# A change to a kernel

A Trainium2 kernel in raw Bass. Each change is traced through the code before it is run; then its result is given, and at the end why.

## The inputs

From the reference program:

~~~python
kernel_name = 'mk_recurrent_d2_jaxref_r4_2cc86b'
~~~

The reference program's inputs, by name, type and shape:

~~~text
L0_attn_hidden: float32 [8, 512, 256]
L0_attn_W_in: float32 [1024, 256]
L0_attn_conv_w: float32 [512, 1, 4]
L0_attn_conv_b: float32 [512]
L0_attn_Wx: float32 [96, 512]
L0_attn_Wdt: float32 [512, 64]
L0_attn_bdt: float32 [512]
L0_attn_A_log: float32 [512, 16]
L0_attn_D: float32 [512]
L0_attn_conv_w_b: float32 [512, 1, 4]
L0_attn_conv_b_b: float32 [512]
L0_attn_Wx_b: float32 [96, 512]
L0_attn_Wdt_b: float32 [512, 64]
L0_attn_bdt_b: float32 [512]
L0_attn_A_b_log: float32 [512, 16]
L0_attn_D_b: float32 [512]
L0_attn_W_out: float32 [256, 512]
L0_ffn_Wr: float32 [8, 256]
L0_ffn_br: float32 [8]
L0_ffn_Wl1: float32 [8, 256, 1024]
L0_ffn_bl1: float32 [8, 1024]
L0_ffn_Wl2: float32 [8, 512, 256]
L0_ffn_bl2: float32 [8, 256]
L0_ffn_biases_N: float32 [8]
L1_attn_ln1_g: float32 [256]
L1_attn_ln1_b: float32 [256]
L1_attn_wq: float32 [256, 256]
L1_attn_wk: float32 [256, 256]
L1_attn_wv: float32 [256, 256]
L1_attn_wo: float32 [256, 256]
L1_attn_ln2_g: float32 [256]
L1_attn_ln2_b: float32 [256]
L1_attn_cms_w1: float32 [3, 256, 1024]
L1_attn_cms_b1: float32 [3, 1024]
L1_attn_cms_w2: float32 [3, 1024, 256]
L1_attn_cms_b2: float32 [3, 256]
L1_ffn_W: float32 [256, 256]
L1_ffn_b: float32 [256]
L1_ffn_V_r: float32 [256, 32]
L1_ffn_C: float32 [256, 32]
~~~

## The kernel

This version passes the check below. Parts that the changes do not touch are left out, as marked.

~~~python
import concourse.bass as bass
from concourse import mybir
from contextlib import ExitStack
P = 128
NB, L, DM = 8, 512, 256
DI, NS, R, KC = 512, 16, 64, 4
NE, HE = 8, 512
NH, HD = 16, 16
LV, HID = 3, 1024
RX = R + 2 * NS
RC = 32
NC = L // P
TC = NB * NC
KD = DM // P
DB = DI // P
HB = HE // P
SEG = L + 1
EPS = 1e-5
RING = 2
HS = 4
TPB = -(-(2 * TC + NE - 1) // (NB * RING)) * RING
T0 = (TPB + 1) // 2
NT = TPB * (NB - 1) + T0
assert NT >= 2 * TC + NE - 1
CW = 0
CB = CW + 2 * DB * KC
BD = CB + 2 * DB
SD = BD + 2 * DB
AL = SD + 2 * DB
# ... lines 30 to 35 left out
class Chain:
    def __init__(self, eng, sem, base=0):
        self.eng, self.sem, self.base, self.n = eng, sem, base, 0
    def mark(self, ins):
        self.n += 1
        ins.then_inc(self.sem, 1)
    def link(self, ins):
        self.mark(ins)
        self.eng.wait_ge(self.sem, self.base + self.n)
def apart(eng, sem):
    eng.sem_inc(sem, 1)
def bass_mamba_moe_then_linear_attention_mlp(nc, x, w_inT, w_xT, w_dtT, w_outT, cols0, rows0, w_rT, wl1, bl1c, wl2, bl2,
# ... lines 48 to 51 left out
    ALU = mybir.AluOpType
    ACT = mybir.ActivationFunctionType
    AX = mybir.AxisListType.X
    def scratch(name, shape):
        return nc.dram_tensor(name, shape, f32, kind="Internal").ap()
# ... lines 57 to 64 left out
    with ctx:
        def sb(name, shape, dt=f32, where=ctx):
            return where.enter_context(nc.sbuf_tensor(name, shape, dt))
        def sem(name):
            return ctx.enter_context(nc.semaphore(name))
        bank = [ctx.enter_context(nc.psum_tensor(f"bank{i}", [P, 512], f32)) for i in range(8)]
# ... lines 71 to 76 left out
        def s0(name, shape, dt=f32):
            return sb(name, shape, dt, lay0)
# ... lines 79 to 82 left out
        cols = s0("cols", [P, NCOL0])
        held = s0("held", [P, TC * DM])
        xa = held[:, :].rearrange("p (c d) -> p c d", d=DM)
        def part(at, n, inner):
            return held[:, at:at + n].rearrange("p (k m) -> p k m", m=inner)
        N_W1, N_W2, N_YA = KD * 2 * HE, HB * DM, NC * DI
        assert RING * (N_W1 + N_W2) + N_YA <= TC * DM
        w_sem = sem("weights_in")
        N_W = 6
        placed, zeroed, grouped = sem("placed"), sem("zeroed"), sem("grouped")
        layR = ExitStack()
        with layR:
            def sr(name, shape, dt=f32):
                return sb(name, shape, dt, layR)
# ... lines 97 to 125 left out
            def _(sp):
# ... lines 127 to 139 left out
                sp.dma_start(w_in[:, :, :], w_inT.rearrange("(k p) m -> p k m", p=P)).then_inc(w_sem, 16)
                sp.dma_start(cols[:, :], cols0).then_inc(w_sem, 16)
                for d in range(2):
                    sp.dma_start(w_x[:, d, :, :], w_xT[d].rearrange("(k p) m -> p k m", p=P)).then_inc(w_sem, 16)
# ... lines 144 to 149 left out
            def _(pool):
                def step(ins):
                    count[0] += 1
                    ins.then_inc(g0, 1)
                    pool.wait_ge(g0, count[0])
                count = [0]
# ... lines 156 to 166 left out
            def _(act):
                for b in range(NB):
                    act.wait_ge(var0, b + 1)
                    nc.scalar.activation(sd[:, NC * b:NC * (b + 1)], rs[:, NC * b:NC * (b + 1)], ACT.Sqrt).then_inc(std0, 1)
                    for k in range(KD):
                        act.wait_ge(aT_ps, KD * b + k + 1)
                        if b >= 2 and k == 0:
                            act.wait_ge(aT_outs[b % 2], 16 * (b // 2))
                        nc.scalar.activation(xaT[b % 2][:, k, :], bank[2 * (b % 2) + k][:, :], ACT.Copy).then_inc(aT_ready, 1)
                act.wait_ge(shift, 1)
                nc.scalar.activation(ex[:, :, :], ex[:, :, :], ACT.Exp).then_inc(exped, 1)
            @blockR.vector
            def _(dve):
                ch = Chain(dve, v0)
                def tt(o, a, c, op):
                    ch.link(nc.vector.tensor_tensor(o, a, c, op))
                for b in range(NB):
# ... lines 184 to 190 left out
                    ch.link(last)
                    nc.vector.tensor_scalar(rs[:, cs[0]:cs[-1] + 1], mv[:, cs[0]:cs[-1] + 1, 1], EPS, None, ALU.add).then_inc(var0, 1)
                    dve.wait_ge(std0, b + 1)
                    ch.link(nc.vector.reciprocal(rs[:, cs[0]:cs[-1] + 1], sd[:, cs[0]:cs[-1] + 1]))
# ... lines 195 to 202 left out
                def over_chunks(row):
                    return row.rearrange("p (c e) -> p c e", c=1).broadcast_to(whole)
# ... lines 205 to 216 left out
                tt(m1[:, :, :], over_chunks(iota_e[:, :]), idxf[:, :, 1:2].broadcast_to(whole), ALU.is_equal)
                nc.vector.tensor_tensor(ms[:, :, :], m0[:, :, :], m1[:, :, :], ALU.add).then_inc(chosen, 1)
                dve.wait_ge(cnt_ps, 1)
                totals = bank[6][:, 0:TC * NE].rearrange("p (c e) -> p c e", e=NE)
# ... lines 221 to 243 left out
                ch.link(nc.vector.reduce_sum(ownf[:, :, :], own[:, :, :], axis=AX))
                ch.link(nc.vector.tensor_scalar(owner[:, :], ownf[:, :, 0], float(NE - 1), None, ALU.min))
                dve.wait_ge(exped, 1)
                ch.link(nc.vector.reduce_sum(red[:, :, :], ex[:, :, :], axis=AX))
                ch.link(nc.vector.reciprocal(red[:, :, :], red[:, :, :]))
                tt(ex[:, :, :], ex[:, :, :], red[:, :, :].broadcast_to(whole), ALU.mult)
                tt(tmp[:, :, :], ex[:, :, :], ms[:, :, :], ALU.mult)
                ch.link(nc.vector.reduce_sum(red[:, :, :], tmp[:, :, :], axis=AX))
                ch.link(nc.vector.reciprocal(red[:, :, :], red[:, :, :]))
                tt(ex[:, :, :], ex[:, :, :], red[:, :, :].broadcast_to(whole), ALU.mult)
                for k, m in enumerate((m0, m1)):
                    tt(tmp[:, :, :], m[:, :, :], ex[:, :, :], ALU.mult)
                    ch.link(nc.vector.reduce_sum(share[:, k, :].rearrange("p (c a) -> p c a", a=1), tmp[:, :, :], axis=AX))
            @blockR.tensor
            def _(pe):
                pe.wait_ge(g0, 7)
                pe.wait_ge(wr_in, 32)
                def scores(b):
                    for c in range(NC):
                        for k in range(KD):
                            last = nc.tensor.matmul(bank[7][:, (NC * b + c) * NE:(NC * b + c + 1) * NE],
                                                    xaT[b % 2][:, k, c * P:(c + 1) * P], w_r[:, k, :],
                                                    start=(k == 0), stop=(k == KD - 1))
                    return last
                for b in range(NB):
                    pe.wait_ge(xa_ready, b + 1)
                    for k in range(KD):
                        for c in range(NC):
                            last = nc.tensor.transpose(bank[2 * (b % 2) + k][:, c * P:(c + 1) * P],
                                                       xa[:, NC * b + c, k * P:(k + 1) * P], ident[:, :])
                        last.then_inc(aT_ps, 1)
                    pe.wait_ge(aT_ready, KD * (b + 1))
                    last = scores(b)
                last.then_inc(sc_ps, 1)
                pe.wait_ge(chosen, 1)
                flat = ms[:, :, :].rearrange("p c e -> p (c e)")
                nc.tensor.matmul(bank[5][:, 0:TC * NE], before[:, :], flat, start=True, stop=True)
                nc.tensor.matmul(bank[6][:, 0:TC * NE], ones[:, :], flat, start=True, stop=True).then_inc(cnt_ps, 1)
        with lay0:
            one_row = s0("one_row", [1, P])
            xnT = s0("xnT", [P, KD, L])
            xpad = s0("xpad", [P, DB, L + 2 * (KC - 1)])
            zs = s0("zs", [P, DB, L])
            xc = [s0(f"xc{i}", [P, DB, L]) for i in range(2)]
            dt = [s0(f"dt{i}", [P, DB, L]) for i in range(2)]
            u = [s0(f"u{i}", [P, DB, L]) for i in range(2)]
            xdT = s0("xdT", [R + 2 * NS, L])
            ct = [s0(f"ct{i}", [P, NC, NS]) for i in range(2)]
            bb = [s0(f"bb{i}", [P, 2, L]) for i in range(2)]
            dA = [s0(f"dA{i}", [P, DB, SEG]) for i in range(2)]
            hs = [s0(f"hs{i}", [P, DB, SEG]) for i in range(HS)]
            yacc = part(RING * (N_W1 + N_W2), N_YA, DI)
            ysum = s0("ysum", [P, DB, L])
            so = s0("so", [P, NC, DM])
            w1 = [part(i * N_W1, N_W1, 2 * HE) for i in range(RING)]
            w2 = [part(RING * N_W1 + i * N_W2, N_W2, DM) for i in range(RING)]
            b1 = [s0(f"b1_{i}", [P, 2 * HB]) for i in range(RING)]
            b2 = [s0(f"b2_{i}", [1, DM]) for i in range(RING)]
            xg = [s0(f"xg{i}", [P, DM]) for i in range(RING)]
            yg = [s0(f"yg{i}", [P, DM]) for i in range(RING)]
            xgT = s0("xgT", [P, KD, P])
            sa = s0("sa", [P, HB, P])
            hE = s0("hE", [P, HB, P])
            setup_v, setup_g, setup_a = sem("setup_v"), sem("setup_g"), sem("setup_a")
            xnT_in, p_ps, p_used = sem("xnT_in"), sem("prep_ps"), sem("prep_used")
            conv_chain, conv_done, xc_ready = sem("conv_chain"), sem("conv_done"), sem("xc_ready")
            b_stored, bb_in = sem("b_stored"), [sem("bb_in0"), sem("bb_in1")]
            a_chain, sp_done, dt_sum, u_ready = sem("a_chain"), sem("sp_done"), sem("dt_sum"), sem("u_ready")
            dA_ready, dBu_ready, scan_done = sem("dA_ready"), sem("dBu_ready"), sem("scan_done")
            hT_ready, hT_used, yb_ps = sem("hT_ready"), sem("hT_used"), sem("yb_ps")
            y_read, y_chain, y_ready, o_ps, so_ready, so_stored = (sem(n) for n in ("y_read", "y_chain", "y_ready", "o_ps", "so_ready", "so_stored"))
            e_in = [sem(f"expert_in{i}") for i in range(RING)]
            y_st = [sem(f"yg_stored{i}") for i in range(RING)]
            xgT_ps, xgT_ready, ab_ps, sa_ready, hE_ready, l2_ps, yg_ready = (
                sem(n) for n in ("xgT_ps", "xgT_ready", "ab_ps", "sa_ready", "hE_ready", "l2_ps", "yg_ready"))
            PREP = {n: [] for n in range(NS)}
            for k in range(DB):
                PREP[k].append(("proj", k))
                PREP[min(1 + k, 3)].append(("conv", k))
                PREP[6 + k].append(("dt", k))
            PREP[4] += [("gate z", 0)] + [("silu", k) for k in range(DB)]
            PREP[5].append(("xd", 0))
            PREP[9] += [("soft", 0), ("c", 0)]
            USE = {"proj": 0, "xd": 4, "dt": 5, "c": 9}
            def tile_pieces(d, none):
                out = {n: [] for n in range(NS)}
                for i in range(0 if none else T0 if d == 0 else TPB - T0):
                    for at, piece in enumerate(("x", "up", "gate", "down")):
                        out[3 * i + at].append((piece, i + d * T0))
                return out
            def units(b, last):
                for d in range(2):
                    yield d, 2 * b + d, tile_pieces(d, last and d == 1), not (last and d == 1)
            def batches(eng, body):
                body(0, False)
                with eng.Fori(0, NB - 2) as b:
                    body(b + 1, False)
                body(NB - 1, True)
            def later(number):
                return not (isinstance(number, int) and number == 0)
            block = lay0.enter_context(nc.Block())
            @block.sync
            def _(sp):
                def load_tile(t, i):
                    r = i % RING
                    e = sp.value_load(owner[0:1, bass.ds(t, 1)], min_val=0, max_val=NE - 1)
                    sp.dma_start(xg[r][:, :], xg_dram[bass.ds(t * P, P), :]).then_inc(e_in[r], 16)
                    sp.dma_start(w1[r][:, :, :], wl1[e].rearrange("(k p) h -> p k h", p=P)).then_inc(e_in[r], 16)
                    sp.dma_start(w2[r][:, :, :], wl2[e].rearrange("(k p) d -> p k d", p=P)).then_inc(e_in[r], 16)
                    sp.dma_start(b1[r][:, :], bl1c[e]).then_inc(e_in[r], 16)
                    sp.dma_start(b2[r][:, :], bl2[bass.ds(e, 1), :]).then_inc(e_in[r], 16)
                def load_pair(d, p):
                    sp.dma_start(bb[p % 2][:, :, :], b_dram[d, 2 * p:2 * p + 2, :].partition_broadcast(P)).then_inc(bb_in[p % 2], 16)
                def store_b(d, unit):
                    sp.wait_ge(p_used, 10 * unit + USE["xd"] + 1)
                    sp.dma_start(b_dram[d], xdT[R:R + NS, :]).then_inc(b_stored, 16)
                    sp.wait_ge(b_stored, 16 * (unit + 1))
                    apart(sp, idle)
                sp.dma_start(xnT[:, :, :], xnT_dram[0]).then_inc(xnT_in, 16)
                sp.sem_inc(so_stored, 16)
                for q in y_st:
                    sp.sem_inc(q, 16)
                store_b(0, 0)
                for p in range(2):
                    load_pair(0, p)
                sp.wait_ge(grouped, 16 * 2 * TC)
                for i in range(RING):
                    load_tile(i, i)
                sp.wait_ge(dBu_ready, 2)
                load_pair(0, 2)
                def body(b, last):
                    for d, unit, tiles, more in units(b, last):
                        for n in range(NS):
                            if n == 4 and d == 0 and later(b):
                                sp.wait_ge(so_ready, 2 * b)
                                sp.dma_start(s_dram[b - 1], so[:, :, :]).then_inc(so_stored, 16)
                            if n == 4 and d == 0 and not last:
                                sp.wait_ge(p_used, 10 * (unit + 1) + DB)
                                sp.dma_start(xnT[:, :, :], xnT_dram[b + 1]).then_inc(xnT_in, 16)
                            if n == 8 and more:
                                store_b(1 - d, unit + 1)
                            for piece, i in tiles[n]:
                                if piece == "down":
                                    t = TPB * b + i
                                    sp.wait_ge(yg_ready, t + 2)
                                    sp.dma_start(yg_dram[bass.ds(t * P, P), :], yg[i % RING][:, :]).then_inc(y_st[i % RING], 16)
                                    if not (last and i + RING >= T0):
                                        load_tile(t + RING, i)
                            if n % 2 == 0:
                                p = n // 2 + 3
                                if p < NS // 2 or more:
                                    sp.wait_ge(dBu_ready, NS * unit + n + 4)
                                    load_pair(d if p < NS // 2 else 1 - d, p % (NS // 2))
                batches(sp, body)
                sp.wait_ge(so_ready, 2 * NB)
# ... lines 399 to 403 left out
            def _(pool):
# ... lines 405 to 409 left out
                for c in range(TC):
                    for k in range(2):
                        nc.gpsimd.indirect_dma_start(
                            out=xg_dram, out_offset=bass.IndirectOffsetOnAxis(slot[:, k, c:c + 1], 0),
                            in_=xa[:, c, :], in_offset=None).then_inc(grouped, 16)
                def soft(d, unit, quarter):
                    h = slice(quarter % 2 * DB // 2, (quarter % 2 + 1) * DB // 2)
                    if quarter == 0:
                        pool.wait_ge(sp_done, unit + 1)
                    if quarter < 2:
                        nc.gpsimd.tensor_tensor(dt[d][:, h, :], dt[d][:, h, :], u[d][:, h, :], ALU.add).then_inc(dt_sum, 1)
                    else:
                        pool.wait_ge(dt_sum, 2 * unit + 2)
                        nc.gpsimd.tensor_tensor(u[d][:, h, :], dt[d][:, h, :], xc[d][:, h, :], ALU.mult).then_inc(u_ready, 1)
                def state(d, unit, n):
                    step = NS * unit + n
                    if n == 0:
                        pool.wait_ge(u_ready, 2 * unit + 2)
                    if n % 2 == 0:
                        pool.wait_ge(bb_in[n // 2 % 2], 16 * (4 * unit + n // 4 + 1))
                    if later(unit) or n >= HS:
                        pool.wait_ge(hT_ready, NC * (step - HS + 1))
                    row = bb[n // 2 % 2][:, n % 2:n % 2 + 1, :].broadcast_to([P, DB, L])
                    nc.gpsimd.tensor_tensor(hs[n % HS][:, :, 1:], u[d][:, :, :], row, ALU.mult).then_inc(dBu_ready, 1)
                def body(b, last):
                    for d, unit, _, more in units(b, last):
                        for n in range(NS):
                            state(d, unit, n)
                            if n >= NS - 2 and more:
                                for quarter in (0, 1) if n == NS - 2 else (2, 3):
                                    soft(1 - d, unit + 1, quarter)
                for quarter in range(4):
                    soft(0, 0, quarter)
                batches(pool, body)
            @block.scalar
            def _(act):
                act.wait_ge(w_sem, 16 * N_W)
                a_cols = cols[:, AL:AL + 2 * DB * NS]
                nc.scalar.activation(a_cols, a_cols, ACT.Exp).then_inc(setup_a, 1)
                act.sem_inc(yg_ready, 1)
                def output(b, h, at):
                    act.wait_ge(o_ps, 2 * b + h + 1)
                    nc.scalar.activation(so[:, 2 * h:2 * h + 2, :], bank[at][:, :].rearrange("p (c d) -> p c d", d=DM), ACT.Copy)\
                      .then_inc(so_ready, 1)
                def prepare(what, k, d, unit, b=0, first=False):
                    use = 10 * unit + USE.get(what, 0) + k
                    if what in USE:
                        act.wait_ge(p_ps, use + 1)
                    if what == "proj" and d == 1 and k == 0 and later(b):
                        act.wait_ge(y_ready, b)
                    if what == "proj":
                        if d == 0:
                            nc.scalar.activation(xpad[:, k, KC - 1:KC - 1 + L], bank[7][:, :], ACT.Copy).then_inc(p_used, 1)
                        else:
                            nc.scalar.activation(zs[:, k, :], bank[7][:, :], ACT.Copy).then_inc(p_used, 1)
                    elif what == "gate z":
                        if d == 1:
                            act.wait_ge(p_used, 10 * unit + DB)
                            nc.scalar.activation(zs[:, :, :], zs[:, :, :], ACT.Silu)
                    elif what == "silu":
                        act.wait_ge(conv_done, DB * unit + k + 1)
                        nc.scalar.activation(xc[d][:, k, :], u[d][:, k, :], ACT.Silu,
                                             bias=cols[:, CB + DB * d + k:CB + DB * d + k + 1]).then_inc(xc_ready, 1)
                    elif what == "xd":
                        if not first:
                            act.wait_ge(b_stored, 16 * unit)
                        nc.scalar.activation(xdT[:, :], bank[7][0:R + 2 * NS, :], ACT.Copy).then_inc(p_used, 1)
                    elif what == "c":
                        turned_c = bank[7][:, 0:NC * RX].rearrange("p (c n) -> p c n", n=RX)[:, :, R + NS:]
                        nc.scalar.activation(ct[d][:, :, :], turned_c, ACT.Copy)\
                          .then_inc(p_used, 1)
                    elif what == "dt":
                        bias = cols[:, BD + DB * d + k:BD + DB * d + k + 1]
                        nc.scalar.activation(dt[d][:, k, :], bank[7][:, :], ACT.Relu, bias=bias)
                        nc.scalar.activation(u[d][:, k, :], bank[7][:, :], ACT.Abs, bias=bias).then_inc(p_used, 1)
                        act.wait_ge(p_used, use + 1)
                        nc.scalar.activation(u[d][:, k, :], u[d][:, k, :], ACT.Exp, scale=-1.0).then_inc(a_chain, 1)
                    elif what == "soft":
                        act.wait_ge(a_chain, DB * unit + DB)
                        nc.scalar.activation(u[d][:, :, :], u[d][:, :, :], ACT.Ln, bias=1.0).then_inc(sp_done, 1)
                def state(d, unit, n):
                    step = NS * unit + n
                    if n == 0:
                        act.wait_ge(dt_sum, 2 * unit + 2)
                    act.wait_ge(scan_done, step + 1)
                    for k in range(DB):
                        at = AL + (d * DB + k) * NS + n
                        last = nc.scalar.activation(dA[n % 2][:, k, 1:], dt[d][:, k, :], ACT.Exp, scale=cols[:, at:at + 1])
                    last.then_inc(dA_ready, 1)
                def tile(piece, b, i):
                    t, r = TPB * b + i, i % RING
                    if piece == "x":
                        act.wait_ge(xgT_ps, t + 1)
                        nc.scalar.activation(xgT[:, :, :], bank[6][:, 0:DM].rearrange("p (k t) -> p k t", t=P), ACT.Copy)\
                          .then_inc(xgT_ready, 1)
                    elif piece == "up":
                        act.wait_ge(ab_ps, t + 1)
                        for m in range(HB):
                            last = nc.scalar.activation(sa[:, m, :], bank[4][:, m * P:(m + 1) * P], ACT.Silu, bias=b1[r][:, m:m + 1])
                        last.then_inc(sa_ready, 1)
                    elif piece == "down":
                        act.wait_ge(l2_ps, t + 1)
                        act.wait_ge(y_st[r], 16 * (TPB // RING * b + i // RING + 1))
                        nc.scalar.activation(yg[r][:, :], bank[5][:, 0:DM], ACT.Copy).then_inc(yg_ready, 1)
                def body(b, last):
                    for d, unit, tiles, more in units(b, last):
                        for n in range(NS):
                            if n + 3 < NS:
                                state(d, unit, n + 3)
                            elif more:
                                state(1 - d, unit + 1, n + 3 - NS)
                            for piece, i in sorted(tiles[n], key=lambda p: p[0] == "x"):
                                tile(piece, b, i)
                            if more:
                                for what, k in PREP[n]:
                                    prepare(what, k, 1 - d, unit + 1, b)
                            if d == 0 and n in (1, 2) and later(b):
                                if n == 1:
                                    act.wait_ge(so_stored, 16 * b)
                                output(b - 1, n - 1, 6)
                for n in range(NS):
                    for what, k in PREP[n]:
                        prepare(what, k, 0, 0, 0, True)
                act.wait_ge(setup_v, 1)
                for n in range(3):
                    state(0, 0, n)
                batches(act, body)
                act.wait_ge(so_stored, 16 * NB)
                for h in range(2):
                    output(NB - 1, h, h)
            @block.vector
            def _(dve):
                for i in range(2):
                    nc.vector.memset(dA[i][:, :, 0:1], 0.0).then_inc(scan_done, 1)
                nc.vector.memset(xpad[:, :, 0:KC - 1], 0.0).then_inc(hT_used, 1)
                nc.vector.memset(xpad[:, :, KC - 1 + L:], 0.0).then_inc(hT_used, 1)
                dve.sem_inc(hT_used, NC - 2)
                dve.wait_ge(hT_used, NC)
                dve.wait_ge(w_sem, 16 * N_W)
                dve.wait_ge(setup_a, 1)
                a_cols = cols[:, AL:AL + 2 * DB * NS]
                nc.vector.tensor_scalar(a_cols, a_cols, -1.0, None, ALU.mult).then_inc(setup_v, 1)
                def conv(k, d, unit):
                    if d == 0:
                        dve.wait_ge(p_used, 10 * unit + k + 1)
                    ch = Chain(dve, conv_chain, (DB * unit + k) * (KC - 1))
                    for t in range(KC):
                        at = t if d == 0 else 2 * (KC - 1) - t
                        tap = cols[:, CW + (d * DB + k) * KC + t:CW + (d * DB + k) * KC + t + 1]
                        src = xpad[:, k, at:at + L]
                        if t == 0:
                            ch.link(nc.vector.tensor_scalar(u[d][:, k, :], src, tap, None, ALU.mult))
                        else:
                            ins = nc.vector.scalar_tensor_tensor(out=u[d][:, k, :], in0=src, scalar=tap, in1=u[d][:, k, :],
                                                                 op0=ALU.mult, op1=ALU.add)
                            if t < KC - 1:
                                ch.link(ins)
                    ins.then_inc(conv_done, 1)
                def scan(d, unit, n):
                    step = NS * unit + n
                    dve.wait_ge(dA_ready, step + 1)
                    dve.wait_ge(dBu_ready, step + 1)
                    h, decay = (t[:, :, :].rearrange("p k l -> p (k l)") for t in (hs[n % HS], dA[n % 2]))
                    if d == 1:
                        h, decay = h[:, ::-1], decay[:, ::-1]
                    dve.wait_ge(scan_done, step + 2)
                    nc.vector.tensor_tensor_scan(h, decay, h, 0.0, ALU.mult, ALU.add).then_inc(scan_done, 1)
                def weigh(d, unit, n):
                    step = NS * unit + n
                    if n == 0:
                        dve.wait_ge(p_used, 10 * unit + USE["c"] + 1)
                    for c in range(NC):
                        dve.wait_ge(hT_ready, 4 * step + c + 1)
                        if c == 0:
                            dve.wait_ge(hT_used, 4 * step + 4)
                        if n == 0:
                            ins = nc.vector.tensor_scalar(yacc[:, c, :], bank[c][:, :], ct[d][:, c, n:n + 1], None, ALU.mult)
                        else:
                            ins = nc.vector.scalar_tensor_tensor(out=yacc[:, c, :], in0=bank[c][:, :], scalar=ct[d][:, c, n:n + 1],
                                                                 in1=yacc[:, c, :], op0=ALU.mult, op1=ALU.add)
                        ins.then_inc(hT_used, 1)
                def gate(b, i):
                    t, r = TPB * b + i, i % RING
                    dve.wait_ge(sa_ready, t + 1)
                    for m in range(HB):
                        last = nc.vector.scalar_tensor_tensor(out=hE[:, m, :], in0=bank[5][:, m * P:(m + 1) * P],
                                                              scalar=b1[r][:, HB + m:HB + m + 1], in1=sa[:, m, :],
                                                              op0=ALU.add, op1=ALU.mult)
                    last.then_inc(hE_ready, 1)
                def finish(d, unit, b):
                    dst = ysum if d == 0 else xc[1]
                    if d == 0 and later(b):
                        dve.wait_ge(o_ps, 2 * b)
                    for k in range(DB):
                        dve.wait_ge(yb_ps, DB * unit + k + 1)
                        last = nc.vector.scalar_tensor_tensor(
                            out=dst[:, k, :], in0=xc[d][:, k, :], scalar=cols[:, SD + DB * d + k:SD + DB * d + k + 1],
                            in1=bank[k][:, :], op0=ALU.mult, op1=ALU.add)
                    last.then_inc(y_read, 1)
                    if d == 0:
                        return
                    dve.wait_ge(y_read, unit + 1)
                    Chain(dve, y_chain, b).link(nc.vector.tensor_tensor(ysum[:, :, :], ysum[:, :, :], xc[1][:, :, :], ALU.add))
                    nc.vector.scalar_tensor_tensor(out=ysum[:, :, :], in0=ysum[:, :, :], scalar=0.5, in1=zs[:, :, :],
                                                   op0=ALU.mult, op1=ALU.mult).then_inc(y_ready, 1)
                def body(b, last):
                    for d, unit, tiles, more in units(b, last):
                        for n in range(NS):
# ... lines 618 to 625 left out
                            if more:
                                for what, k in PREP[n]:
                                    if what == "conv":
                                        conv(k, 1 - d, unit + 1)
                        finish(d, unit, b)
                for k in range(DB):
# ... lines 632 to 637 left out
            def _(pe):
                mm = nc.tensor.matmul
                pe.wait_ge(w_sem, 16 * N_W)
                pe.wait_ge(setup_g, HS + 1)
                def prepare(what, k, d, unit, b, first=False):
                    if what not in USE:
                        return
                    use = 10 * unit + USE[what] + k
                    if what == "proj":
                        if k == 0 and d == 0:
                            pe.wait_ge(xnT_in, 16 * (b + 1))
                        if not (first and k == 0):
                            pe.wait_ge(p_used, use)
                        at = (d * DB + k) * P
                        for j in range(KD):
                            last = mm(bank[7][:, :], w_in[:, j, at:at + P], xnT[:, j, :], start=(j == 0), stop=(j == KD - 1))
                    elif what == "xd":
                        pe.wait_ge(xc_ready, DB * unit + DB)
                        pe.wait_ge(p_used, use)
                        for j in range(DB):
                            last = mm(bank[7][0:R + 2 * NS, :], w_x[:, d, j, :], xc[d][:, j, :], start=(j == 0), stop=(j == DB - 1))
                    elif what == "c":
                        pe.wait_ge(p_used, use)
                        for c in range(NC):
                            last = nc.tensor.transpose(bank[7][:, c * RX:(c + 1) * RX], xdT[:, c * P:(c + 1) * P], ident[0:RX, 0:RX])
                    elif what == "dt":
                        pe.wait_ge(p_used, use)
                        last = mm(bank[7][:, :], w_dt[:, d, k * P:(k + 1) * P], xdT[0:R, :], start=True, stop=True)
                    last.then_inc(p_ps, 1)
                def output(h, at):
                    for c in range(2 * h, 2 * h + 2):
                        for k in range(DB):
                            last = mm(bank[at][:, DM * (c % 2):DM * (c % 2 + 1)], ysum[:, k, c * P:(c + 1) * P],
                                      w_out[:, k, :], start=(k == 0), stop=(k == DB - 1))
                    last.then_inc(o_ps, 1)
                def turn(unit, n):
                    step = NS * unit + n
                    pe.wait_ge(scan_done, step + 3)
                    for c in range(NC):
                        pe.wait_ge(hT_used, 4 * step + c + 1)
                        for k in range(DB):
                            last = nc.tensor.transpose(bank[c][:, k * P:(k + 1) * P], hs[n % HS][:, k, 1 + c * P:1 + (c + 1) * P],
                                                       ident[:, :])
                        last.then_inc(hT_ready, 1)
# ... lines 682 to 703 left out
                def body(b, last_batch):
                    for d, unit, tiles, more in units(b, last_batch):
# ... lines 706 to 721 left out
                        for k in range(DB):
                            if k == 0:
                                pe.wait_ge(hT_used, 4 * NS * (unit + 1) + 4)
                            for c in range(NC):
                                last = nc.tensor.transpose(bank[k][:, c * P:(c + 1) * P], yacc[:, c, k * P:(k + 1) * P], ident[:, :])
# ... lines 727 to 735 left out
        with lay1:
            def s1(name, shape, dt=f32):
                return sb(name, shape, dt, lay1)
            HM = HID // P
# ... lines 740 to 789 left out
            N_WA, N_WC = 7, 2
            BESIDE = {n: [] for n in range(LV * HM)}
# ... lines 792 to 802 left out
            def beside(stage1, stage2, a, m):
                for n in range(LV * HM):
                    if m is not None:
                        stage2(m, n // HM, n % HM)
                    if a is not None:
                        for piece, c in BESIDE[n]:
                            stage1(a, piece, c)
            def all_batches(eng, run):
                run(0, None)
                with eng.Fori(0, NB - 1) as i:
                    run(i + 1, i)
                run(None, NB - 1)
            block1 = lay1.enter_context(nc.Block())
            @block1.sync
            def _(sp):
                def load(b):
                    sp.dma_start(xin[:, :, :], x_v[b]).then_inc(xs_in, 16)
                    sp.dma_start(s_in[:, :, :], s_dram[b]).then_inc(xs_in, 16)
                def store(b):
                    sp.wait_ge(o_ready, b + 1)
                    sp.dma_start(out_v[b], ot[:, :, :]).then_inc(o_stored, 16)
                sp.sem_inc(o_stored, 16)
                load(0)
                for dst, src in ((wqkv_sb, wqkv), (wo_sb, wo), (wf_sb, w_fT), (vr_sb, v_r)):
                    sp.dma_start(dst[:, :, :], src.rearrange("(k p) m -> p k m", p=P)).then_inc(wa_sem, 16)
                sp.dma_start(cf_sb[:, :], c_fT).then_inc(wa_sem, 16)
                sp.dma_start(cols_sb[:, :], cols1).then_inc(wa_sem, 16)
                sp.dma_start(rows_sb[:, :, :], rows1.partition_broadcast(P)).then_inc(wa_sem, 16)
                sp.wait_ge(y_in, 16 * 2 * NC)
                for dst, src in ((cms1_sb, cms1), (cms2_sb, cms2)):
                    sp.dma_start(dst[:, :, :, :], src.rearrange("l (k p) m -> p l k m", p=P)).then_inc(wc_sem, 16)
                sp.wait_ge(head_read, 1)
                load(1)
# ... lines 836 to 843 left out
            def _(pool):
                def step(ins):
                    count[0] += 1
                    ins.then_inc(set1_g, 1)
                    pool.wait_ge(set1_g, count[0])
                def gather(b):
                    nc.gpsimd.tensor_copy(cur[:, :, :], slot[:, :, bass.ds(NC * b, NC)]).then_inc(cur_ready, 1)
                    pool.wait_ge(cur_ready, b + 1)
                    apart(pool, idle)
                    for c in range(NC):
                        for k, dst in enumerate((ya, yb)):
                            nc.gpsimd.indirect_dma_start(
                                out=dst[:, c, :], out_offset=None, in_=yg_dram,
                                in_offset=bass.IndirectOffsetOnAxis(cur[:, k, c:c + 1], 0)).then_inc(y_in, 16)
# ... lines 858 to 880 left out
            def _(act):
                act.wait_ge(wa_sem, 16 * N_WA)
                def col(i):
                    return cols_sb[:, i:i + 1]
                def stage1(a, piece, c):
                    if piece == "moe":
                        act.wait_ge(moe_sum, a + 1)
                        nc.scalar.activation(th[:, :, :], xh[:, :, :], ACT.Tanh, scale=0.5).then_inc(moe_tanh, 1)
                    elif piece.startswith("norm"):
                        act.wait_ge(var1, 3 * a + int(piece[4:]) + 1)
                        nc.scalar.activation(sd1[:, :], rs1[:, :], ACT.Sqrt).then_inc(std1, 1)
                    elif piece == "x":
# ... lines 893 to 896 left out
                        for k in range(KD):
                            act.wait_ge(bT_ps, 4 * a + KD + k + 1)
                            nc.scalar.activation(xmT[:, k, :], bank[2 + k][:, :], ACT.Copy).then_inc(bT_ready, 1)
                    elif piece == "q":
                        for k in range(KD):
                            act.wait_ge(qk_ps, 4 * a + k + 1)
                            nc.scalar.activation(qT[:, k, :], bank[k][:, :], ACT.Copy).then_inc(q_ready, 1)
                    elif piece == "k":
                        for k in range(KD):
# ... lines 906 to 911 left out
                    elif piece == "f":
                        act.wait_ge(f_ps, a + 1)
                        nc.scalar.activation(fT[:, :], bank[0][0:RC, :], ACT.Copy).then_inc(f_ready, 1)
                    elif piece == "silu":
                        act.wait_ge(g_sum, a + 1)
                        nc.scalar.activation(th[:, :, :], gt[:, :, :], ACT.Tanh, scale=0.5).then_inc(g_tanh, 1)
                    elif piece == "state":
                        act.wait_ge(y_ps, NC * a + c + 1)
                        nc.scalar.activation(yt[:, c, :], bank[2][:, 0:DM], ACT.Copy).then_inc(yt_ready, 1)
                    elif piece == "yT":
                        for k in range(KD):
                            act.wait_ge(yT_ps, KD * a + k + 1)
                            nc.scalar.activation(yT[:, k, :], bank[k][:, :], ACT.Copy).then_inc(yT_ready, 1)
                    elif piece == "t2":
                        for k in range(KD):
# ... lines 927 to 929 left out
                def stage2(m, lv, h):
                    act.wait_ge(h_ps, HM * LV * m + HM * lv + h + 1)
                    nc.scalar.activation(gl[h % 2][:, :], bank[4 + h % 2][:, :], ACT.Gelu_apprx_tanh, bias=col(C1 + HM * lv + h))\
                      .then_inc(gl_ready, 1)
                    if h == HM - 1 and lv < LV - 1:
                        for k in range(KD):
                            act.wait_ge(l_ps, 2 * LV * m + 2 * lv + k + 1)
                            nc.scalar.activation(mT[lv + 1][:, k, :], bank[6 + k][:, :], ACT.Identity, bias=col(C2 + KD * lv + k))\
                              .then_inc(l_ready, 1)
                all_batches(act, lambda a, m: beside(stage1, stage2, a, m))
            @block1.vector
            def _(dve):
                dve.wait_ge(wa_sem, 16 * N_WA)
                dve.sem_inc(l_used, 1)
                def norm_head(src, ch):
                    for c in range(NC):
                        last = nc.vector.bn_stats(st1[:, c, :], src[:, c, :])
                    ch.link(last)
                    apart(dve, idle)
                    for c in range(NC):
                        last = nc.vector.bn_aggr(mv1[:, c, :], st1[:, c, :])
                    ch.link(last)
                    nc.vector.tensor_scalar(rs1[:, :], mv1[:, :, 1], EPS, None, ALU.add).then_inc(var1, 1)
                def norm_tail(dst, src, a, nth, ch):
                    dve.wait_ge(std1, 3 * a + nth + 1)
                    ch.link(nc.vector.reciprocal(rs1[:, :], sd1[:, :]))
                    for c in range(NC):
                        last = nc.vector.tensor_scalar(dst[:, c, :], src[:, c, :], mv1[:, c, 0:1], rs1[:, c:c + 1],
                                                       ALU.subtract, ALU.mult)
                    return last
                def pair(h):
                    return slice(2 * h, 2 * h + 2)
                def wide(i):
                    return bank[i][:, :].rearrange("p (c d) -> p c d", d=DM)
                def stage1(a, piece, c, ch):
                    if piece == "moe":
# ... lines 966 to 977 left out
                        ch.link(nc.vector.scalar_tensor_tensor(out=xh[:, :, :], in0=xh[:, :, :], scalar=0.5, in1=s_in[:, :, :],
                                                               op0=ALU.mult, op1=ALU.mult))
                        nc.vector.tensor_tensor(x1s[:, :, :], xin[:, :, :], xh[:, :, :], ALU.add).then_inc(head_read, 1)
                        dve.wait_ge(head_read, a + 1)
                        apart(dve, idle)
# ... lines 983 to 998 left out
                    elif piece in ("first", "intra", "state"):
# ... lines 1000 to 1004 left out
                        if piece == "state":
                            dve.wait_ge(m_ps, (NC - 1) * a + nxt)
                            nc.vector.tensor_tensor(Ms[:, :, :], bank[3][:, 0:DM].rearrange("p (k m) -> p k m", m=P), hmask[:, :, :],
                                                    ALU.mult).then_inc(m_ready, 1)
                        for r in rs:
                            dve.wait_ge(s_ps, 4 * NC * a + 4 * nxt + r + 1)
                            if r == 0 and nxt >= 1:
                                dve.wait_ge(y_ps, NC * a + nxt)
                            nc.vector.tensor_tensor(sm[:, r, :, :], bank[r % 2][:, :].rearrange("p (h q) -> p h q", q=P), mask[:, :, :],
                                                    ALU.mult).then_inc(sm_ready, 1)
                    elif piece == "silu":
                        dve.wait_ge(g_tanh, a + 1)
# ... lines 1017 to 1031 left out
                def run(a, m):
# ... lines 1033 to 1035 left out
                    if m is not None:
                        dve.wait_ge(o_stored, 16 * (m + 1))
                        apart(dve, idle)
                        for h in range(2):
                            dve.wait_ge(l_ps, 2 * LV * m + 2 * (LV - 1) + h + 1)
                            nc.vector.scalar_tensor_tensor(out=ot[:, pair(h), :], in0=wide(6 + h), scalar=0.5, in1=go[:, pair(h), :],
                                                           op0=ALU.mult, op1=ALU.mult).then_inc(chain2 if h else idle, 1)
                        dve.wait_ge(chain2, m + 1)
                        dve.sem_inc(l_used, 1)
                        nc.vector.tensor_tensor(ot[:, :, :], ot[:, :, :], xo[:, :, :], ALU.add).then_inc(o_ready, 1)
                        dve.wait_ge(o_ready, m + 1)
                        if a is None:
# ... lines 1048 to 1054 left out
            def _(pe):
                mm = nc.tensor.matmul
                pe.wait_ge(wa_sem, 16 * N_WA)
                def turn(src, at, done):
                    for k in range(KD):
                        for c in range(NC):
                            last = nc.tensor.transpose(bank[at + k][:, c * P:(c + 1) * P], src[:, c, k * P:(k + 1) * P], ident[:, :])
                        last.then_inc(done, 1)
                def scores(a, c, rs):
                    cs = slice(c * P, (c + 1) * P)
                    for r in rs:
                        if c >= 1 or r >= 2:
                            pe.wait_ge(sm_ready, 4 * NC * a + 4 * c + r - 1)
                        for h in range(4):
                            k, o = h // 2, h % 2
                            last = mm(bank[r % 2][:, h * P:(h + 1) * P], kT[o][32 * r:32 * r + 32, k, cs], qT[32 * r:32 * r + 32, k, cs],
                                      start=True, stop=True)
                        last.then_inc(s_ps, 1)
                def values(a, c, rs):
                    for r in rs:
                        pe.wait_ge(sm_ready, 4 * NC * a + 4 * c + r + 1)
                        for h in range(4):
                            head = 8 * (h // 2) + 2 * r + h % 2
                            last = mm(bank[2][:, head * HD:(head + 1) * HD], sm[:, r, h, :], kv[:, c, DM + head * HD:DM + (head + 1) * HD],
                                      start=(c == 0 and r == 0 and h == 0), stop=(r == 3 and h == 3), skip_group_check=True)
                    return last
                def stage1(a, piece, c):
# ... lines 1082 to 1085 left out
                    elif piece in ("q", "k"):
                        at = 0 if piece == "q" else 2
                        pe.wait_ge(bT_ready, 4 * a + 2 + at)
                        for m in range(at, at + KD):
                            for k in range(KD):
                                last = mm(bank[m][:, :], wqkv_sb[:, k, m * P:(m + 1) * P], hT[:, k, :], start=(k == 0), stop=(k == KD - 1))
                            last.then_inc(qk_ps, 1)
                    elif piece in ("kv01", "kv23"):
                        pe.wait_ge(q_ready, 6 * a + (2 if piece == "kv01" else 6))
                        for c in (0, 1) if piece == "kv01" else (2, 3):
                            for k in range(KD):
# ... lines 1097 to 1148 left out
                def up(m, lv, h):
                    if h == 0 and lv == 0:
                        pe.wait_ge(m_in, KD * m + KD)
                    elif h == 0:
                        pe.wait_ge(l_ready, 2 * (LV - 1) * m + 2 * lv)
                    for k in range(KD):
                        last = mm(bank[4 + h % 2][:, :], cms1_sb[:, lv, k, h * P:(h + 1) * P], mT[lv][:, k, :],
                                  start=(k == 0), stop=(k == KD - 1))
                    last.then_inc(h_ps, 1)
# ... lines 1158 to 1195 left out
def kernel(**inputs):
# ... lines 1197 to 1202 left out
    def columns(v):
        return v.reshape(-1, P).T
    def pair(name, back):
        return a[f0[0] + name], a[f0[0] + back]
# ... lines 1207 to 1226 left out
    args = [nc.dram_tensor(k, v.shape, _mybir.dt.from_np(v.dtype), kind="ExternalInput").ap() for k, v in arrays.items()]
    args.append(nc.dram_tensor("out", (NB, L, DM), _mybir.dt.float32, kind="ExternalOutput").ap())
# ... lines 1229 to 1232 left out
~~~

## The check

Each version is built for the chip and then run in the instruction-level simulator with its race detector on. The run must end, and the outputs must be finite and agree with the reference within bounds. A version can fail by a data race, a semaphore race, a deadlock, NaN or inf, wrong values, a read of memory that it has not written, or a refusal by the build. The simulator fills memory that was never written with NaN and refuses most reads of bytes that still belong to an earlier tile.

## Change 1, to the kernel above

~~~diff
--- before.py
+++ after.py
@@ -306,6 +306,7 @@
             hE = s0("hE", [P, HB, P])
             setup_v, setup_g, setup_a = sem("setup_v"), sem("setup_g"), sem("setup_a")
             xnT_in, p_ps, p_used = sem("xnT_in"), sem("prep_ps"), sem("prep_used")
+            tap_done = sem("tap_done")
             conv_chain, conv_done, xc_ready = sem("conv_chain"), sem("conv_done"), sem("xc_ready")
             b_stored, bb_in = sem("b_stored"), [sem("bb_in0"), sem("bb_in1")]
             a_chain, sp_done, dt_sum, u_ready = sem("a_chain"), sem("sp_done"), sem("dt_sum"), sem("u_ready")
@@ -325,6 +326,9 @@
             PREP[5].append(("xd", 0))
             PREP[9] += [("soft", 0), ("c", 0)]
             USE = {"proj": 0, "xd": 4, "dt": 5, "c": 9}
+            def tapped(k, d, t):
+                at = t if d == 0 else 2 * (KC - 1) - t
+                return xpad[:, k, at:at + L], cols[:, CW + (d * DB + k) * KC + t:CW + (d * DB + k) * KC + t + 1]
             def tile_pieces(d, none):
                 out = {n: [] for n in range(NS)}
                 for i in range(0 if none else T0 if d == 0 else TPB - T0):
@@ -462,6 +466,13 @@
                             nc.scalar.activation(xpad[:, k, KC - 1:KC - 1 + L], bank[7][:, :], ACT.Copy).then_inc(p_used, 1)
                         else:
                             nc.scalar.activation(zs[:, k, :], bank[7][:, :], ACT.Copy).then_inc(p_used, 1)
+                    elif what == "conv":
+                        if d == 0:
+                            act.wait_ge(p_used, 10 * unit + k + 1)
+                        if k == 0 and not (isinstance(unit, int) and unit < 2):
+                            act.wait_ge(dBu_ready, NS * (unit - 1))
+                        src, tap = tapped(k, d, 0)
+                        nc.scalar.activation(u[d][:, k, :], src, ACT.Copy, scale=tap).then_inc(tap_done, 1)
                     elif what == "gate z":
                         if d == 1:
                             act.wait_ge(p_used, 10 * unit + DB)
@@ -543,27 +554,21 @@
                     nc.vector.memset(dA[i][:, :, 0:1], 0.0).then_inc(scan_done, 1)
                 nc.vector.memset(xpad[:, :, 0:KC - 1], 0.0).then_inc(hT_used, 1)
                 nc.vector.memset(xpad[:, :, KC - 1 + L:], 0.0).then_inc(hT_used, 1)
+                dve.wait_ge(hT_used, 2)
                 dve.sem_inc(hT_used, NC - 2)
-                dve.wait_ge(hT_used, NC)
                 dve.wait_ge(w_sem, 16 * N_W)
                 dve.wait_ge(setup_a, 1)
                 a_cols = cols[:, AL:AL + 2 * DB * NS]
                 nc.vector.tensor_scalar(a_cols, a_cols, -1.0, None, ALU.mult).then_inc(setup_v, 1)
                 def conv(k, d, unit):
-                    if d == 0:
-                        dve.wait_ge(p_used, 10 * unit + k + 1)
-                    ch = Chain(dve, conv_chain, (DB * unit + k) * (KC - 1))
-                    for t in range(KC):
-                        at = t if d == 0 else 2 * (KC - 1) - t
-                        tap = cols[:, CW + (d * DB + k) * KC + t:CW + (d * DB + k) * KC + t + 1]
-                        src = xpad[:, k, at:at + L]
-                        if t == 0:
-                            ch.link(nc.vector.tensor_scalar(u[d][:, k, :], src, tap, None, ALU.mult))
-                        else:
-                            ins = nc.vector.scalar_tensor_tensor(out=u[d][:, k, :], in0=src, scalar=tap, in1=u[d][:, k, :],
-                                                                 op0=ALU.mult, op1=ALU.add)
-                            if t < KC - 1:
-                                ch.link(ins)
+                    dve.wait_ge(tap_done, DB * unit + k + 1)
+                    ch = Chain(dve, conv_chain, (DB * unit + k) * (KC - 2))
+                    for t in range(1, KC):
+                        src, tap = tapped(k, d, t)
+                        ins = nc.vector.scalar_tensor_tensor(out=u[d][:, k, :], in0=src, scalar=tap, in1=u[d][:, k, :],
+                                                             op0=ALU.mult, op1=ALU.add)
+                        if t < KC - 1:
+                            ch.link(ins)
                     ins.then_inc(conv_done, 1)
                 def scan(d, unit, n):
                     step = NS * unit + n
~~~

### Trace

1. The diff, hunk by hunk.
- A new semaphore `tap_done`.
- A helper `tapped(k, d, t)` returning an `xpad` window of L columns and one `cols` column.
- ACT `prepare` gains a "conv" branch. It waits `p_used` for d == 0 and `dBu_ready` for k == 0 of later units, reads `xpad` and `cols`, writes `u[d][:, k, :]`, and increments `tap_done`.
- DVE startup: `dve.wait_ge(hT_used, 2)` now precedes `dve.sem_inc(hT_used, NC - 2)`, and the wait for NC is gone.
- DVE `conv` drops tap 0 and its `p_used` wait, waits `tap_done`, and its chain base uses KC - 2.

2. Chain and tap counts. Each k now links t = 1 and t = 2, which is two links, and t = 3 increments `conv_done`. The base is (4*unit + k)*2: unit 0, k 0 waits 1, 2; k 1 waits 3, 4; unit 1, k 0 has base 8; the last unit 15, k 3 has base 126 and waits 127, 128. `tap_done` is waited at 4*unit + k + 1: 1, 2, 3, 4 for unit 0, 5 for unit 1, k 0, and 64 at the last. ACT produces exactly one per (unit, k), in the same PREP order. The counts agree.

3. Is `u[d]` free when ACT writes it? The buffer was last read by Pool in `state` of unit - 2, with `nc.gpsimd.tensor_tensor(hs..., u[d]...)`, each step incrementing `dBu_ready`. For unit 2 the wait is `dBu_ready >= 16`, meaning all of unit 0's steps; for unit 3 it is 32; for unit 15 it is 224. Units 0 and 1 have no earlier scan reader. The loop's `unit` is symbolic, so the wait is emitted there. One wait at k = 0 covers k = 1 to 3, since they follow on the same queue. This holds.

4. Tap 0 to tap 1: ACT writes `u`, then attaches `tap_done` to that instruction, so the increment marks completion. DVE waits for it before reading and rewriting the same `u`. The later `silu` reads `u` after `conv_done`. Ordered.

5. The middle columns of `xpad`. ACT's proj writes `xpad[:, k, 3:515]` with `p_used` + 1. For d == 0 tap 0 waits `10 * unit + k + 1`, so its own write has landed. DVE lost that wait, but `tap_done` comes from an instruction that itself waited, so the order carries through. For d == 1 (unit 1) the data are unit 0's; ACT has long passed its waits `p_used >= 1..4` in unit 0's convs. Rewriting at unit 2's proj comes after unit 1's `silu` waited `conv_done`, which follows all the taps.

6. Do the waits close a cycle in the steady state? At n = 3 the passing code already made DVE's conv 3 wait for ACT's proj 3 of the same n, both behind ACT's `state` wait `scan_done >= 16*unit + n + 4`. The new wait at n = 1 and n = 2 has the same form. ACT at n = 1 also does tile "up", which waits on PE's `ab_ps`. The DVE order in `body` (lines 618 to 625) and the PE order (706 to 721) are left out, so nothing more is claimed.

7. Operand legality. The new ACTIVATE reads SBUF fp32, writes SBUF fp32, and takes a [P, 1] `scale`. The Trainium skill's ScalarE page allows scale as a per-partition pointer operand. `cols` columns from CW are loaded under `w_sem`, which ACT waits first, and the exponentiated range starts at AL, so it does not overlap.

8. The edge columns of `xpad`. For d = 0, t = 0, `at` = 0, so the window is columns 0..511 and contains 0..2. Those are written by `nc.vector.memset(xpad[:, :, 0:KC - 1], 0.0).then_inc(hT_used, 1)` on DVE. For d = 1, `at` = 6, the window is 6..517, containing 515..517 from the second memset. Formerly only DVE read these, behind its own `hT_used` wait. What orders ACT now?

9. ACT's stream before unit 0's first tap: wait `w_sem` (DMA), Exp with `setup_a`, `sem_inc(yg_ready)`, proj 0 after `p_ps >= 1`, proj 1 after `p_ps >= 2`, then conv 0 after `p_used >= 1`, ACT's own. PE's `p_ps` rests on `w_sem`, `setup_g`, `xnT_in` and `p_used`. `setup_g` is awaited at HS + 1; its increments stand in left-out lines (405 to 409 are Pool's), and nothing printed ties them to DVE. `setup_a` goes from ACT to DVE, the wrong way. `act.wait_ge(setup_v, 1)` stands after the whole prologue loop, and the first `conv_done` wait is in `silu` at PREP[4], after convs 0 to 3 at PREP[1], [2], [3]. ACT never waits on `hT_used`.

10. So the four tap reads of unit 0 have no path from the DVE memset. Engines run independently and meet only through semaphores, as the Trainium skill's architecture overview states. In time the memset will probably land early, because ACT waits for weight DMAs, so NaN is unlikely; yet the pair stays unordered. Unit 1's reads of 515..517 follow `conv_done` from DVE, whose taps come after `wait_ge(hT_used, 2)`, so those are ordered.

11. The moved wait: two memset increments, a wait for 2, then + 2 gives 4. PE's first `turn` also waits `scan_done >= 3`, behind DVE's later work, so no ambiguous count follows.

12. Weighing. Counts, the reuse of `u`, and operands hold. The unclosed access is ACT's read of `xpad` columns 0..2 in unit 0 against DVE's memset. It appears in the prologue before any steady-state question, and it is unordered on every schedule. The forecast is that the race detector reports it as a data race.

Verdict before the run: it fails with a data race (chance of passing: 7 in 100).

### Result

The version failed with a data race.

~~~text
RaceCondition: Single-core race (core 0)
READ(xpad) without proper synchronization with prior op WRITE(xpad) which is DVE instruction #225, but this READ is only synchronized with DVE instructions through #222.
Prior Instruction I-3754 : DVE Memset out=[dt.float32@xpad_set:[[2072, 128], [518, 4], [1, 3]]] mode=Const constant=0  update:S[hT_used]++1
Current Instruction I-2487 : ACT Activation wait:S[prep_used]>=1 out=[dt.float32@u0_set:[[2048, 128], [1, 512]]] in=[dt.float32@xpad_set:[[2072, 128], [1, 512]], 0, dt.float32@cols_set:[[184, 128], [1, 1]], 0] func=ActivationFunctionType.Copy  update:S[tap_done]++1
~~~

## Trying a fix

Step 10 found this. Prior instruction I-3754 is the DVE memset of `xpad` columns 0 to 2, DVE #225; current I-2487 is ACT's tap 0 into `u0`, synchronized only through DVE #222. ACT must wait for the memsets, so `hT_used` at 2 goes first in its stream.

~~~diff
--- before.py
+++ after.py
@@ -448,4 +448,5 @@
             @block.scalar
             def _(act):
+                act.wait_ge(hT_used, 2)
                 act.wait_ge(w_sem, 16 * N_W)
                 a_cols = cols[:, AL:AL + 2 * DB * NS]
~~~

Both memset increments are needed to reach 2, and DVE adds `NC - 2` only after its own wait for 2, so no uncounted increment can race. The memsets wait for nothing from ACT in this block, so no startup cycle forms. One wait covers all four k. The remaining risk is a hidden fault in the steady state, where left-out DVE and PE lines set the order; the printed counts and the reuse of `u` hold. Chance of passing: 87 in 100.

The patched version passed the check.

The pass confirms that the added wait orders all of unit 0's tap reads after both memsets, in the simulator; the patched version was not run on a chip. It cures the fault and keeps tap 0 on ACT. Standing first in ACT's stream, the wait also holds back `setup_a`'s Exp and the first proj copies from overlapping the memsets. Just before the prologue's `for n in range(NS):` loop would also do.

## Why change 1 failed

The deciding rule, from the Trainium skill's architecture overview, is that engines synchronize only through semaphores. Before the change every tap ran on DVE behind `dve.wait_ge(hT_used, NC)`; a wait in DVE's stream orders another engine only where that engine waits, directly or through a chain of other engines' waits, for something DVE signals after it, and ACT had no such wait before unit 0's taps. On a chip the order rests on timing alone. The weight DMAs probably let the memset land first, but nothing guarantees it, and a late memset would feed stale bytes to the first convolution (not run).

The trace in hindsight. Steps 8 to 10 decided it. One detail of step 9 is false: `PREP[1]` holds ("conv", 0) before ("proj", 1), because the k = 0 pass of the loop appends the conv first, so ACT runs proj 0, conv 0 and then proj 1. The verdict does not rest on it, since neither proj brings a wait on DVE. Step 9 rested partly on left-out lines for `setup_g`; the message settles that no path reached the memset. Step 6 left the steady-state cycle open because of left-out DVE and PE lines; the patched version, with the same convs and waits there, settles it in the simulator. The same pass supports the counts of step 2, the reuse of `u` in step 3 and the operand legality of step 7. The race result does not measure the timing that step 10 weighs.

To carry over. When a read moves to another engine, list every writer of its whole window, padding columns set once at startup included, and check that the new engine itself has a wait that reaches each writer. A wait on the old engine does not carry over by itself; it counts only if a semaphore chain leads from it to the new engine before the read, as `conv_done` does for unit 1.
